# Rescheduling one software-pipelined transformer-layer turn: PSUM bank assignment, engine instruction order, and activation-table preloading

A Trainium2 kernel in raw Bass, reviewed for correctness before it was run.

## The reference

~~~python
import numpy as np
import jax
import jax.numpy as jnp
def _softmax(x, axis=-1):
    return jax.nn.softmax(x, axis=axis)
def _gelu(x):
    return jax.nn.gelu(x, approximate=True)
def _silu(x):
    return jax.nn.silu(x)
def _sigmoid(x):
    return jax.nn.sigmoid(x)
def _layernorm(x, axis=-1, eps=1e-05):
    m = jnp.mean(x, axis=axis, keepdims=True)
    v = jnp.var(x, axis=axis, keepdims=True)
    return (x - m) / jnp.sqrt(v + eps)
def _scatter_add(tgt, idx, src, axis=0):
    return tgt.at[idx].add(src)
def _segment_sum(src, seg, n):
    return jax.ops.segment_sum(src, seg, n)
kernel_name = 'mk_pixart_seq_d1_seqx_r4_6361f2'
def setup_inputs(seed: int=0):
    np.random.seed(seed)
    _w = jnp.asarray
    def _rec_inputs():
        import jax
        import jax.numpy as jnp
        _rk = jax.random.key(seed)
        x = -0.0002928 + 1 * jax.random.normal(jax.random.fold_in(_rk, 1), (32, 256, 256), jnp.float32)
        _lenS = 256 - jax.random.randint(jax.random.fold_in(_rk, 7), (32,), 0, max(1, 256 // 4) + 1, jnp.int32)
        _lenS2 = 77 - jax.random.randint(jax.random.fold_in(_rk, 8), (32,), 0, max(1, 77 // 4) + 1, jnp.int32)
        cond_1024 = 0.000887014 + 1.03683 * jax.random.normal(jax.random.fold_in(_rk, 11), (32, 256), jnp.float32)
        _ctx_1024P = jax.random.normal(jax.random.fold_in(_rk, 12), (32, 16, 256), jnp.float32)
        _ctx_1024c = jax.random.dirichlet(jax.random.fold_in(_rk, 512), 0.3 * jnp.ones((16,), jnp.float32), (32, 77))
        _ctx_1024t = jnp.einsum('bsk,bkd->bsd', _ctx_1024c, _ctx_1024P)
        _ctx_1024t = _ctx_1024t * jax.lax.rsqrt(jnp.mean(jnp.square(_ctx_1024t)) + 1e-12) * 0.953939
        ctx_1024 = 0.00086875 + 0.999764 * (_ctx_1024t + 0.3 * jax.random.normal(jax.random.fold_in(_rk, 612), (32, 77, 256), jnp.float32))
        return (x, cond_1024, ctx_1024)
    x, cond_1024, ctx_1024 = _rec_inputs()
    def _L0_xcond_setup():
        import jax, jax.numpy as jnp
        import numpy as np
        import math
        D_MODEL = 256
        N_HEADS = 16
        HEAD_DIM = D_MODEL // N_HEADS
        D_FF = 1024
        EPS = 1e-05
        ROPE_BASE = 10000.0
        def _rope(t):
            L, Dh = (t.shape[1], t.shape[-1])
            half = Dh // 2
            inv_freq = 1.0 / ROPE_BASE ** (jnp.arange(half, dtype=t.dtype) / half)
            ang = jnp.arange(L, dtype=t.dtype)[:, None] * inv_freq[None, :]
            cos = jnp.cos(ang)[None, :, None, :]
            sin = jnp.sin(ang)[None, :, None, :]
            t1, t2 = (t[..., :half], t[..., half:])
            return jnp.concatenate([t1 * cos - t2 * sin, t2 * cos + t1 * sin], axis=-1)
        def _adaln(x, emb, w, b):
            e = emb[:, 0, :]
            gb = e @ w.T + b
            gamma, beta = jnp.split(gb, 2, axis=-1)
            mu = x.mean(-1, keepdims=True)
            var = x.var(-1, keepdims=True)
            xn = (x - mu) * jax.lax.rsqrt(var + EPS)
            return xn * (1.0 + gamma[:, None, :]) + beta[:, None, :]
        def _attn(q, k, v):
            scale = 1.0 / math.sqrt(HEAD_DIM)
            scores = jnp.einsum('bqhd,bkhd->bhqk', q, k) * scale
            w = jax.nn.softmax(scores, axis=-1)
            out = jnp.einsum('bhqk,bkhd->bqhd', w, v)
            B, Lq = (out.shape[0], out.shape[1])
            return out.reshape(B, Lq, D_MODEL)
        key = jax.random.key(seed)
        ks = jax.random.split(key, 24)
        s = 0.02
        inp = {'x': jax.random.normal(ks[0], (2, 512, D_MODEL), jnp.float32), 'noise_emb': jax.random.normal(ks[1], (2, 1, D_MODEL), jnp.float32), 'context': jax.random.normal(ks[2], (2, 256, D_MODEL), jnp.float32), 'ln1_w': jax.random.normal(ks[3], (2 * D_MODEL, D_MODEL), jnp.float32) * s, 'ln1_b': jax.random.normal(ks[4], (2 * D_MODEL,), jnp.float32) * s, 'ln2_w': jax.random.normal(ks[5], (2 * D_MODEL, D_MODEL), jnp.float32) * s, 'ln2_b': jax.random.normal(ks[6], (2 * D_MODEL,), jnp.float32) * s, 'ln3_w': jax.random.normal(ks[7], (2 * D_MODEL, D_MODEL), jnp.float32) * s, 'ln3_b': jax.random.normal(ks[8], (2 * D_MODEL,), jnp.float32) * s, 'qkv_w': jax.random.normal(ks[9], (3 * D_MODEL, D_MODEL), jnp.float32) * s, 'sa_out_w': jax.random.normal(ks[10], (D_MODEL, D_MODEL), jnp.float32) * s, 'q_w': jax.random.normal(ks[11], (D_MODEL, D_MODEL), jnp.float32) * s, 'k_w': jax.random.normal(ks[12], (D_MODEL, D_MODEL), jnp.float32) * s, 'v_w': jax.random.normal(ks[13], (D_MODEL, D_MODEL), jnp.float32) * s, 'ca_out_w': jax.random.normal(ks[14], (D_MODEL, D_MODEL), jnp.float32) * s, 'ffn_w1': jax.random.normal(ks[15], (D_FF, D_MODEL), jnp.float32) * s, 'ffn_b1': jax.random.normal(ks[16], (D_FF,), jnp.float32) * s, 'ffn_w2': jax.random.normal(ks[17], (D_MODEL, D_FF), jnp.float32) * s, 'ffn_b2': jax.random.normal(ks[18], (D_MODEL,), jnp.float32) * s}
        return inp
    _L0_xcond_all = _L0_xcond_setup()
    _L0_xcond_in = {k: v for k, v in _L0_xcond_all.items() if k in ('ln1_w', 'ln1_b', 'ln2_w', 'ln2_b', 'ln3_w', 'ln3_b', 'qkv_w', 'sa_out_w', 'q_w', 'k_w', 'v_w', 'ca_out_w', 'ffn_w1', 'ffn_b1', 'ffn_w2', 'ffn_b2')}
    del _L0_xcond_all
    return {'x': x, 'cond_1024': cond_1024, 'ctx_1024': ctx_1024, 'L0_xcond_ln1_w': _L0_xcond_in['ln1_w'], 'L0_xcond_ln1_b': _L0_xcond_in['ln1_b'], 'L0_xcond_ln2_w': _L0_xcond_in['ln2_w'], 'L0_xcond_ln2_b': _L0_xcond_in['ln2_b'], 'L0_xcond_ln3_w': _L0_xcond_in['ln3_w'], 'L0_xcond_ln3_b': _L0_xcond_in['ln3_b'], 'L0_xcond_qkv_w': _L0_xcond_in['qkv_w'], 'L0_xcond_sa_out_w': _L0_xcond_in['sa_out_w'], 'L0_xcond_q_w': _L0_xcond_in['q_w'], 'L0_xcond_k_w': _L0_xcond_in['k_w'], 'L0_xcond_v_w': _L0_xcond_in['v_w'], 'L0_xcond_ca_out_w': _L0_xcond_in['ca_out_w'], 'L0_xcond_ffn_w1': _L0_xcond_in['ffn_w1'], 'L0_xcond_ffn_b1': _L0_xcond_in['ffn_b1'], 'L0_xcond_ffn_w2': _L0_xcond_in['ffn_w2'], 'L0_xcond_ffn_b2': _L0_xcond_in['ffn_b2']}
def reference(x, cond_1024, ctx_1024, L0_xcond_ln1_w, L0_xcond_ln1_b, L0_xcond_ln2_w, L0_xcond_ln2_b, L0_xcond_ln3_w, L0_xcond_ln3_b, L0_xcond_qkv_w, L0_xcond_sa_out_w, L0_xcond_q_w, L0_xcond_k_w, L0_xcond_v_w, L0_xcond_ca_out_w, L0_xcond_ffn_w1, L0_xcond_ffn_b1, L0_xcond_ffn_w2, L0_xcond_ffn_b2):
    import jax
    import jax.numpy as jnp
    def _L0_xcond_ref(x, noise_emb, context, ln1_w, ln1_b, ln2_w, ln2_b, ln3_w, ln3_b, qkv_w, sa_out_w, q_w, k_w, v_w, ca_out_w, ffn_w1, ffn_b1, ffn_w2, ffn_b2):
        import jax, jax.numpy as jnp
        import numpy as np
        import math
        D_MODEL = 256
        N_HEADS = 16
        HEAD_DIM = D_MODEL // N_HEADS
        D_FF = 1024
        EPS = 1e-05
        ROPE_BASE = 10000.0
        def _rope(t):
            L, Dh = (t.shape[1], t.shape[-1])
            half = Dh // 2
            inv_freq = 1.0 / ROPE_BASE ** (jnp.arange(half, dtype=t.dtype) / half)
            ang = jnp.arange(L, dtype=t.dtype)[:, None] * inv_freq[None, :]
            cos = jnp.cos(ang)[None, :, None, :]
            sin = jnp.sin(ang)[None, :, None, :]
            t1, t2 = (t[..., :half], t[..., half:])
            return jnp.concatenate([t1 * cos - t2 * sin, t2 * cos + t1 * sin], axis=-1)
        def _adaln(x, emb, w, b):
            e = emb[:, 0, :]
            gb = e @ w.T + b
            gamma, beta = jnp.split(gb, 2, axis=-1)
            mu = x.mean(-1, keepdims=True)
            var = x.var(-1, keepdims=True)
            xn = (x - mu) * jax.lax.rsqrt(var + EPS)
            return xn * (1.0 + gamma[:, None, :]) + beta[:, None, :]
        def _attn(q, k, v):
            scale = 1.0 / math.sqrt(HEAD_DIM)
            scores = jnp.einsum('bqhd,bkhd->bhqk', q, k) * scale
            w = jax.nn.softmax(scores, axis=-1)
            out = jnp.einsum('bhqk,bkhd->bqhd', w, v)
            B, Lq = (out.shape[0], out.shape[1])
            return out.reshape(B, Lq, D_MODEL)
        B, L, D = x.shape
        L_ctx = context.shape[1]
        res = x
        xn = _adaln(x, noise_emb, ln1_w, ln1_b)
        qkv = xn @ qkv_w.T
        q, k, v = jnp.split(qkv, 3, axis=-1)
        q = _rope(q.reshape(B, L, N_HEADS, HEAD_DIM))
        k = _rope(k.reshape(B, L, N_HEADS, HEAD_DIM))
        v = v.reshape(B, L, N_HEADS, HEAD_DIM)
        sa = _attn(q, k, v) @ sa_out_w.T
        x = res + sa
        res = x
        xn = _adaln(x, noise_emb, ln2_w, ln2_b)
        q = _rope((xn @ q_w.T).reshape(B, L, N_HEADS, HEAD_DIM))
        k = _rope((context @ k_w.T).reshape(B, L_ctx, N_HEADS, HEAD_DIM))
        v = (context @ v_w.T).reshape(B, L_ctx, N_HEADS, HEAD_DIM)
        ca = _attn(q, k, v) @ ca_out_w.T
        x = res + ca
        res = x
        xn = _adaln(x, noise_emb, ln3_w, ln3_b)
        h = jax.nn.gelu(xn @ ffn_w1.T + ffn_b1, approximate=False)
        x = res + (h @ ffn_w2.T + ffn_b2)
        return x
    x = _L0_xcond_ref(x, cond_1024[:, None, :], ctx_1024, L0_xcond_ln1_w, L0_xcond_ln1_b, L0_xcond_ln2_w, L0_xcond_ln2_b, L0_xcond_ln3_w, L0_xcond_ln3_b, L0_xcond_qkv_w, L0_xcond_sa_out_w, L0_xcond_q_w, L0_xcond_k_w, L0_xcond_v_w, L0_xcond_ca_out_w, L0_xcond_ffn_w1, L0_xcond_ffn_b1, L0_xcond_ffn_w2, L0_xcond_ffn_b2)
    return x
_drawn_inputs = setup_inputs
def setup_inputs(seed=0):
    import zlib
    import numpy as np
    out = dict(_drawn_inputs(seed))
    spreads = {}
    factors = {'L0_xcond_ln1_b': 29.496,
     'L0_xcond_ln2_w': 8.0,
     'L0_xcond_ln2_b': 8.0,
     'L0_xcond_ln3_b': 8.0,
     'L0_xcond_q_w': 8.0,
     'L0_xcond_k_w': 8.0,
     'L0_xcond_ffn_b1': 7.608,
     'L0_xcond_ffn_b2': 2.889}
    for name, (base, spread) in spreads.items():
        noise = np.random.default_rng([zlib.crc32(name.encode()), seed]).standard_normal(out[name].shape)
        drawn = base * np.exp(spread * noise) if base else spread * noise
        out[name] = jnp.asarray(drawn.astype(out[name].dtype))
    for name, factor in factors.items():
        out[name] = (out[name] * factor).astype(out[name].dtype)
    return out
~~~

## The kernel before

This version passed the check below.

Parts that the change does not touch are left out, as marked.

~~~python
from contextlib import ExitStack
import concourse.bass as bass
from concourse import mybir
B, L, D, H, DH, DFF, LC = 32, 256, 256, 16, 16, 1024, 77
P = 128
NT = L // P
NC = D // P
NF = DFF // P
NPAIR = H // 2
SROW = P // 2
NS = 3 * DH
NSM = NS + 2
VW = 32
GRP = P // VW
NG = H // GRP
LCE = LC + LC % 2
EPS = 1e-5
SCALE = 1.0 / DH ** 0.5
A_STACKS = NPAIR
B_STACKS = NPAIR // 2 + 2
A_MAX, B_MAX = NT * NPAIR, NT * NPAIR // 2
A_EXP, B_EXP = H, H // 2
NSLOT = 8
PHASE = {"L": 2, "N": 1, "A": 0, "B": -1, "T": -2, "F": -3}
FIRST_LOOP, END_LOOP = 4, B - 2
# ... lines 26 to 78 left out
def layer_kernel(nc, x, ctx, cond_t, rope, wqkv, wsa, wq, wkv, wca, w1, w2, lnw, lnb, b1, b2, out):
    f32, f32r = mybir.dt.float32, mybir.dt.float32r
    ALU, ACT, AX = mybir.AluOpType, mybir.ActivationFunctionType, mybir.AxisListType
    x_d = x.rearrange("b (t p) d -> b p t d", p=P)
    out_d = out.rearrange("b (t p) d -> b p t d", p=P)
    with ExitStack() as es:
        def sb(name, shape, dt=f32):
            return es.enter_context(nc.sbuf_tensor(name, shape, dt))
        def sem(name):
            return es.enter_context(nc.semaphore(name))
        def event(name, per, inc=1):
            return Event(sem(name), per, inc, HELD)
        names = [("qkv", NC * 3 * D, wqkv), ("sa", NC * D, wsa), ("q", NC * D, wq), ("kv", NC * 2 * D, wkv),
                 ("w1", NC * DFF, w1), ("w2", NF * D, w2), ("ca", NC * D, wca)]
        w_at, total = {}, 0
        for n, cols, _ in names:
            w_at[n] = (total, cols)
            total += cols
        w_hi, w_lo = sb("w_hi", [P, total], f32r), sb("w_lo", [P, total], f32r)
        def weight(name, chunks):
            a, cols = w_at[name]
            return (w_hi[:, a:a + cols].rearrange("p (c n) -> p c n", c=chunks),
                    w_lo[:, a:a + cols].rearrange("p (c n) -> p c n", c=chunks))
        ident, ident_r = sb("ident", [P, P]), sb("ident_r", [P, P], f32r)
        rope_t = sb("rope_t", [P, NT, 3, 8])
        gb = sb("gb", [P, 3, 4, B])
        lnb_t = sb("lnb_t", [P, 12])
        b1_t, b2_t = sb("b1_t", [P, NF]), sb("b2_t", [P, D])
        minus_half = sb("minus_half", [P, NT])
        fence = {s: sb(f"fence_{s}", [P, 1]) for s in "ABC"}
        pool_fence = sb("pool_fence", [P, 32])
        cond_s = sb("cond_s", [P, NC, B])
        x_in, xa, xt, xc = (sb(n, [P, NT, D]) for n in ("x_in", "xa", "xt", "xc"))
        ctx_in = sb("ctx_in", [LC, D])
        xn = {"A": sb("xn_A", [P, NT, D]), "B": sb("xn_BC", [P, NT, D])}
        xn["C"] = xn["B"]
        stats = {s: sb(f"stats_{s}", [P, NT, 6]) for s in "ABC"}
        mv = {s: sb(f"mv_{s}", [P, NT, 2]) for s in "ABC"}
        ve = {s: sb(f"ve_{s}", [P, NT]) for s in "ABC"}
        rstd = {s: sb(f"rstd_{s}", [P, NT]) for s in "ABC"}
        t_f = sb("t_f", [P, NC, L])
        t_hi = {s: sb(f"t_hi_{s}", [P, NC, L], f32r) for s in "ABC"}
        t_lo = {s: sb(f"t_lo_{s}", [P, NC, L], f32r) for s in "ABC"}
        c_hi, c_lo = sb("c_hi", [P, NC, LC], f32r), sb("c_lo", [P, NC, LC], f32r)
        rot_c = sb("rot_c", [P, NT, 2 * D])
        rot_s = sb("rot_s", [P, 2 * D])
        rk_c, rk_s = sb("rk_c", [LC, D]), sb("rk_s", [LC, D])
        q_nat = sb("q_nat", [P, NT, H, SROW], f32r)
        k_nat = sb("k_nat", [P, NT, H, SROW], f32r)
        q_st = {s: sb(f"q_st_{s}", [P, NPAIR, L], f32r) for s in "AB"}
        k_st_a = sb("k_st_a", [P, NPAIR, L], f32r)
        k_st_b = sb("k_st_b", [P, NPAIR, 2, P], f32r)
        v_a = sb("v_a", [P, NT, H, VW])
        v_b = sb("v_b", [LC, H, VW])
        mx = {s: sb(f"mx_{s}", [P, NT, H]) for s in "AB"}
        nm = {s: sb(f"nm_{s}", [P, NT, 2, 2, NPAIR], f32r) for s in "AB"}
        m_rows_t = sb("m_rows_t", [4 * H, L], f32r)
        m_t = {"A": m_rows_t[0:2 * H, :], "B": m_rows_t[2 * H:4 * H, :]}
# ... lines 137 to 139 left out
        o_n = sb("o_n", [P, NT, D])
        o_hi, o_lo = sb("o_hi", [P, NC, L], f32r), sb("o_lo", [P, NC, L], f32r)
        h_f = sb("h_f", [P, 2, 2 * L])
        h_hi, h_lo = sb("h_hi", [P, NF, L], f32r), sb("h_lo", [P, NF, L], f32r)
        psum = {}
        for name in ("gen", "maxs", "exps", "pvs"):
            pair = es.enter_context(nc.psum_tensor(name, [P, 2 * 512], f32))
# ... lines 147 to 151 left out
        HELD = (w_hi_ready, 1)
# ... lines 153 to 157 left out
        rstd_done, xn_done, ln_t = (per_layer(n, "ABC", k) for n, k in (("rstd", 1), ("xn", NT), ("lnT", 1)))
        t_done, thi_done, tlo_done = (per_layer(n, "ABC", k) for n, k in (("t", NC), ("thi", 1), ("tlo", 1)))
        ctx_t, ctx_hi, ctx_lo = event("ctx_t", 1), event("ctx_hi", 1), event("ctx_lo", 1)
        a_proj, b_kv, b_q = event("a_proj", NT + 1), event("b_kv", 1), event("b_q", 1)
        v_ready = per_layer("v", "AB", 1)
        TILES = {"A": NT, "B": NT + 1}
        cos_done, sin_done = (per_layer(n, "AB", TILES) for n in ("cos", "sin"))
        rot_done = per_layer("rot", "AB", {s: 2 * n for s, n in TILES.items()})
        PIECES = {"A": 2 * NT, "B": NT + 1}
        nhi_done = per_layer("nhi", "AB", PIECES)
        nlo_done = per_layer("nlo", "AB", PIECES)
        STACKS, MAXES, EXPS = ({"A": a, "B": b} for a, b in ((A_STACKS, B_STACKS), (A_MAX, B_MAX), (A_EXP, B_EXP)))
        st_t = per_layer("stT", "AB", STACKS)
        qst_done = per_layer("qst", "AB", NPAIR // 2)
        kst_done = per_layer("kst", "AB", NPAIR // 2)
        score, mx_done = per_layer("score", "AB", MAXES), per_layer("mx", "AB", MAXES)
        nmhi_done, nm_done = per_layer("nmhi", "AB", NT), per_layer("nm", "AB", NT)
        m_tr, m_copied, m_rows = (per_layer(n, "AB", 1) for n in ("mT", "mcopy", "mrows"))
        m_rows = {s: Event(e.sem, 2, 16, HELD) for s, e in m_rows.items()}
        shifted, p_done = per_layer("shifted", "AB", EXPS), per_layer("p", "AB", EXPS)
        pv, o_copied = per_layer("pv", "AB", NG), per_layer("ocopy", "AB", 2)
        o_nat, rden_done, on_done = (per_layer(n, "AB", NT) for n in ("onat", "rden", "on"))
        o_tr, ohi_done, olo_done = (per_layer(n, "AB", 1) for n in ("oT", "ohi", "olo"))
        proj_out = per_layer("proj", "ABC", 1)
        res_done = per_layer("res", "ABC", 1)
        f1, gelu_done = event("f1", NF // 2), event("gelu", NF)
        hhi_done, hlo_done = event("hhi", NF // 2), event("hlo", NF // 2)
        bank_uses = [("Fout", ("gen", 0), res_done["C"], 1),
                     ("BlnT", ("gen", 1), t_done["B"], NC),
                     ("NlnT", ("gen", 1), t_done["A"], NC),
                     ("Bkv", ("gen", 1), v_ready["B"], 1)]
        for k in range(NPAIR // 2):
            bank_uses += [(f"Aqst{k}", ("exps", 0), qst_done["A"], k + 1),
                          (f"Akst{k}", ("exps", 1), kst_done["A"], k + 1)]
        bank_uses += [(f"Ascore{k}", ("maxs", k % 2), mx_done["A"], k + 1) for k in range(A_MAX)]
        bank_uses += [(f"Tshift{k}", ("exps", k % 2), p_done["B"], k + 1) for k in range(B_EXP)]
        bank_uses += [(f"Tpv{k}", ("pvs", k), o_copied["B"], k + 1) for k in range(2)]
        bank_uses += [("AmT", ("maxs", 0), m_copied["A"], 1),
                      ("Ton0", ("exps", 0), on_done["B"], 1), ("Ton1", ("exps", 1), on_done["B"], 2),
                      ("Bq", ("pvs", 0), sin_done["B"], NT + 1),
                      ("ToT", ("maxs", 1), olo_done["B"], 1),
                      ("Tout", ("maxs", 0), res_done["B"], 1)]
        bank_uses += [(f"Ashift{k}", ("exps", k % 2), p_done["A"], k + 1) for k in range(A_EXP)]
        bank_uses += [(f"Apv{k}", ("pvs", k), o_copied["A"], k + 1) for k in range(2)]
        bank_uses += [(f"Bkst{k}", ("gen", k % 2), kst_done["B"], 2 * k + 2) for k in range(2)]
        bank_uses += [(f"Bqst{k}", ("gen", k % 2), qst_done["B"], k + 1) for k in range(NPAIR // 2)]
        bank_uses += [("ActxT", ("maxs", 1), ctx_lo, 1)]
        bank_uses += [(f"Bscore{k}", ("maxs", k % 2), mx_done["B"], k + 1) for k in range(B_MAX)]
        bank_uses += [("TlnT", ("gen", 0), t_done["C"], NC),
                      ("Nqk0", ("gen", 1), sin_done["A"], 1), ("Nqk1", ("gen", 0), sin_done["A"], 2),
                      ("BmT", ("maxs", 0), m_copied["B"], 1)]
        bank_uses += [(f"Tf{k}", ("maxs", 1 - k % 2), gelu_done, 2 * k + 2) for k in range(NF // 2)]
        bank_uses += [("Aon0", ("exps", 0), on_done["A"], 1), ("Aon1", ("exps", 1), on_done["A"], 2),
                      ("AoT", ("exps", 0), olo_done["A"], 1),
                      ("Aout", ("exps", 1), res_done["A"], 1),
                      ("Nv", ("gen", 1), v_ready["A"], 1)]
        bank_of = {name: where for name, where, _, _ in bank_uses}
        def bank(name):
            return psum[bank_of[name]]
        def halves(t):
            return t[:].rearrange("p c n -> p (c n)")
        block = es.enter_context(nc.Block())
        @block.sync
        def _(sp):
            def const(dst, src):
                sp.dma_start(dst, src).then_inc(ld_const, 16)
            const(cond_s[:], cond_t.rearrange("(c p) b -> p c b", p=P))
            for k, t in enumerate((rot_c, o_st, h_f)):
                const(t[:].rearrange("p a b -> p (a b)").rearrange("p (c n) -> p c n", c=NC),
                      lnw[k].rearrange("(c p) n -> p c n", p=P))
            const(lnb_t[:], lnb)
# ... lines 229 to 238 left out
            def max_rows(bt, s):
                sp.wait_ge(*m_copied[s].at(bt))
                for par in range(2):
                    row, r0 = SROW * par + NS, 2 * par * NPAIR
                    sp.dma_start(q_st[s][row:row + 2, :, :].bitcast(f32),
                                 m_t[s][r0:r0 + 2 * NPAIR, :].bitcast(f32)).then_inc(m_rows[s].sem, 16)
            @of_batch
            def load_input(bt):
# ... lines 247 to 249 left out
            def store(bt):
                sp.wait_ge(*res_done["C"].at(bt))
                sp.dma_start(out_d[bt.times(1)], xc[:]).then_inc(out_stored.sem, 16)
            @of_batch
# ... lines 254 to 267 left out
        def _(pool):
# ... lines 269 to 271 left out
            g.memset(ident[:], 0.0).then_inc(pool_zeroed, 1)
            g.memset(minus_half[:], -0.5).then_inc(const_ready, 1)
            g.memset(v_a_ht[:, :, DH:VW], 0.0).then_inc(pool_zeroed, 1)
            g.memset(v_b[:, :, DH:VW], 0.0).then_inc(pool_zeroed, 1)
# ... lines 276 to 293 left out
            def power(bt, s):
                pool.wait_ge(*var_done[s].at(bt))
                pool.wait_ge(*xn_done[s].at(bt + -1))
                g.tensor_tensor(rstd[s][:], ve[s][:], minus_half[:], ALU.pow).then_inc(rstd_done[s].sem, 1)
            @of_batch
            def residual_and_bias(bt):
                pool.wait_ge(*xn_done["C"].at(bt))
                pool.wait_ge(*out_stored.at(bt + -1))
                g.tensor_tensor(xc[:], xt[:], b2_t[:, None, :].to_broadcast([P, NT, D]), ALU.add)\
                    .then_inc(xc_made.sem, 1)
            @of_batch
            def move_residual(bt):
                pool.wait_ge(*xn_done["B"].at(bt))
                pool.wait_ge(*xc_made.at(bt + -1))
                g.tensor_tensor(pool_fence[:, 0:1], minus_half[:, 0:1], minus_half[:, 0:1], ALU.mult)
                g.tensor_copy(xt[:], xa[:]).then_inc(xt_copied.sem, 1)
            @of_batch
            def gelu_low(bt, k):
# ... lines 312 to 322 left out
                gelu_low(T, 1)
                power(A, "B")
                gelu_low(T, 2)
                gelu_low(T, 3)
            run_turns(pool, [], body)
        @block.scalar
        def _(act):
            s_ = nc.scalar
            t_use = Reuse(HELD, [("B", 0, tlo_done["B"], 1), ("N", 0, tlo_done["A"], 1), ("T", 0, tlo_done["C"], 1)])
            p_use = Reuse(HELD, [(f"T{k}", k, pv["B"], k // 2 + 1) for k in range(B_EXP)]
                          + [(f"A{h}", h % NSLOT, pv["A"], h // GRP + 1) for h in range(A_EXP)])
            o_use = Reuse(HELD, [(f"T{k}", k, o_nat["B"], NT) for k in range(2)]
                          + [(f"A{k}", k, o_nat["A"], NT) for k in range(2)])
            oh_use = Reuse(HELD, [("T", 0, proj_out["B"], 1), ("A", 0, proj_out["A"], 1)])
            nat_use = Reuse(HELD, [("B", 0, st_t["B"], B_STACKS), ("N", 0, st_t["A"], A_STACKS)])
            h_use = Reuse(HELD, [(f"T{k}", k % 2, hlo_done, k + 1) for k in range(NF // 2)])
            def column(ln, c, bt):
                return gb[:, ln, c, bt.off:bt.off + 1] if bt.reg is None else gb[:, ln, c, bass.ds(bt.times(1), 1)]
            @of_batch
            def modulate(bt, phase, s):
                ln = "ABC".index(s)
                act.wait_ge(*ln_t[s].at(bt))
                act.wait_ge(*t_use.before(phase, bt))
                for c in range(NC):
                    s_.activation(t_f[:, c, :], bank(phase + "lnT")[:, c * L:(c + 1) * L], ACT.Identity,
                                  scale=column(ln, c, bt), bias=column(ln, NC + c, bt)).then_inc(t_done[s].sem, 1)
            @of_batch
            def context_high(bt):
                act.wait_ge(*ctx_t.at(bt))
                act.wait_ge(*b_kv.at(bt + -1))
                s_.activation(halves(c_hi), bank("ActxT")[:, 0:NC * LC], ACT.Copy).then_inc(ctx_hi.sem, 1)
            @of_batch
            def values_self(bt):
                act.wait_ge(*a_proj.at(bt, NT + 1))
                act.wait_ge(*pv["A"].at(bt + -1))
                s_.activation(v_a[:].rearrange("p t h w -> p (t h) w")[:, :, 0:DH],
                              bank("Nv").rearrange("p (a d) -> p a d", d=DH), ACT.Copy).then_inc(v_ready["A"].sem, 1)
            @of_batch
            def values_cross(bt):
                act.wait_ge(*b_kv.at(bt))
                act.wait_ge(*sin_done["B"].at(bt, 1))
                act.wait_ge(*pv["B"].at(bt + -1))
                s_.activation(v_b[:, :, 0:DH], bank("Bkv")[0:LC, D:2 * D].rearrange("p (h d) -> p h d", d=DH),
                              ACT.Copy).then_inc(v_ready["B"].sem, 1)
            def stack_high(s, src, dst, blocks):
                out_ = dst[:, :, 0:NS].rearrange("p h (b d) -> p h b d", d=DH)[:, :, blocks, :]
                s_.activation(out_, src.rearrange("p (h d) -> p h d", d=DH)[:, :, None, :]
                              .to_broadcast([out_.shape[0], H, 2, DH]), ACT.Copy).then_inc(nhi_done[s].sem, 1)
            @of_batch
# ... lines 372 to 377 left out
            @of_batch
            def stack_high_cross(bt, k):
                act.wait_ge(*rot_done["B"].at(bt, 2 * k + 2))
                if k == 0:
# ... lines 382 to 386 left out
            def stacks_self(bt, k):
                act.wait_ge(*st_t["A"].at(bt, 2 * k + 1))
                if k == 0:
                    act.wait_ge(*shifted["A"].at(bt + -1))
                s_.activation(q_st["A"][:, 2 * k:2 * k + 2, :], bank(f"Aqst{k}").rearrange("p (a n) -> p a n", a=2),
                              ACT.Copy).then_inc(qst_done["A"].sem, 1)
                act.wait_ge(*st_t["A"].at(bt, 2 * k + 2))
                s_.activation(k_st_a[:, 2 * k:2 * k + 2, :], bank(f"Akst{k}").rearrange("p (a n) -> p a n", a=2),
                              ACT.Copy).then_inc(kst_done["A"].sem, 1)
            @of_batch
            def stack_q_cross(bt, k):
                act.wait_ge(*st_t["B"].at(bt, 2 + k + 1))
                if k == 0:
                    act.wait_ge(*shifted["B"].at(bt + -1))
                s_.activation(q_st["B"][:, 2 * k:2 * k + 2, :], bank(f"Bqst{k}").rearrange("p (a n) -> p a n", a=2),
                              ACT.Copy).then_inc(qst_done["B"].sem, 1)
            @of_batch
            def max_rows(bt, s):
                act.wait_ge(*m_tr[s].at(bt))
                act.wait_ge(*m_rows[s].at(bt + -1))
                s_.activation(m_t[s], bank(s + "mT")[0:2 * H, 0:L], ACT.Copy).then_inc(m_copied[s].sem, 1)
            @of_batch
            def exps(bt, phase, s, k, rows):
                act.wait_ge(*shifted[s].at(bt, k + 1))
                act.wait_ge(*p_use.before(f"{phase}{k}", bt))
                s_.activation(probs[0:rows, k % NSLOT, :], bank(f"{phase}shift{k}")[0:rows, :], ACT.Exp,
                              scale=SCALE).then_inc(p_done[s].sem, 1)
            @of_batch
            def outputs(bt, phase, s, k):
                act.wait_ge(*pv[s].at(bt, 2 * k + 2))
                act.wait_ge(*o_use.before(f"{phase}{k}", bt))
                s_.activation(o_st[:, k, :], bank(f"{phase}pv{k}"), ACT.Copy).then_inc(o_copied[s].sem, 1)
            @of_batch
            def output_high(bt, phase, s):
                act.wait_ge(*o_tr[s].at(bt))
                act.wait_ge(*oh_use.before(phase, bt))
                s_.activation(halves(o_hi), bank(phase + "oT"), ACT.Copy).then_inc(ohi_done[s].sem, 1)
            @of_batch
            def gelu(bt, k):
                act.wait_ge(*f1.at(bt, k + 1))
                act.wait_ge(*h_use.before(f"T{k}", bt))
                for j in range(2):
                    s_.activation(h_f[:, k % 2, j * L:(j + 1) * L], bank(f"Tf{k}")[:, j * L:(j + 1) * L],
                                  ACT.Gelu, bias=b1_t[:, 2 * k + j:2 * k + j + 1]).then_inc(gelu_done.sem, 1)
            act.wait_ge(gb_ready, 12)
            act.wait_ge(const_ready, 5)
            act.wait_ge(w_lo_ready, len(names))
            def body(L_, N, A, B_, T, F):
                stacks_self(A, 0)
                stacks_self(A, 1)
                stacks_self(A, 2)
                modulate(B_, "B", "B")
                stacks_self(A, 3)
                exps(T, "T", "B", 0, LC)
                exps(T, "T", "B", 1, LC)
                exps(T, "T", "B", 2, LC)
                exps(T, "T", "B", 3, LC)
                modulate(N, "N", "A")
                exps(T, "T", "B", 4, LC)
                exps(T, "T", "B", 5, LC)
                outputs(T, "T", "B", 0)
                exps(T, "T", "B", 6, LC)
                exps(T, "T", "B", 7, LC)
                outputs(T, "T", "B", 1)
                max_rows(A, "A")
                stack_high_cross(B_, 0)
                values_cross(B_)
                stack_high_cross(B_, 1)
                output_high(T, "T", "B")
                for h in range(A_EXP):
                    exps(A, "A", "A", h, P)
                    if h == 2:
                        stack_high_cross(B_, 2)
                    if 5 <= h < 9:
                        stack_q_cross(B_, h - 5)
                    if h == 9:
                        context_high(A)
                    if h == 11:
                        outputs(A, "A", "A", 0)
                    if h == 12:
                        modulate(T, "T", "C")
                outputs(A, "A", "A", 1)
                max_rows(B_, "B")
                gelu(T, 0)
                stacks_high_self(N, 0)
                gelu(T, 1)
                output_high(A, "A", "A")
                stacks_high_self(N, 1)
                gelu(T, 2)
                values_self(N)
                gelu(T, 3)
            run_turns(act, [t_use, p_use, o_use, oh_use, h_use, nat_use], body)
        @block.vector
        def _(dve):
            v = nc.vector
            for k, (n, cols, _) in enumerate(names):
                a = w_at[n][0]
                dve.wait_ge(ld_w[k % 2], 16 * (k // 2 + 1))
                stage = probs[:, 4 * (k % 2):4 * (k % 2) + 4, :].rearrange("p a b -> p (a b)")[:, 0:cols]
                v.tensor_copy(w_hi[:, a:a + cols], stage).then_inc(w_hi_ready, 1)
                if k == 0:
                    dve.wait_ge(gb_product, 1)
                    for m in range(12):
                        v.tensor_scalar(gb[:, m // 4, m % 4, :], psum["gen", 0][:, m * B:(m + 1) * B],
                                        lnb_t[:, m:m + 1], 1.0 if m % 4 < NC else 0.0, ALU.add, ALU.add)\
                            .then_inc(gb_ready, 1)
            dve.wait_ge(gb_ready, 12)
# ... lines 494 to 502 left out
            @of_batch
            def split_norm(bt, s):
                dve.wait_ge(*t_done[s].at(bt))
                dve.wait_ge(*norm_used[s].at(bt + -1))
                v.tensor_copy(t_hi[s][:], t_f[:]).then_inc(thi_done[s].sem, 1)
# ... lines 508 to 511 left out
            def context_low(bt):
                dve.wait_ge(*ctx_hi.at(bt))
                dve.wait_ge(*b_kv.at(bt + -1))
                v.tensor_tensor(halves(c_lo), bank("ActxT")[:, 0:NC * LC], halves(c_hi).bitcast(f32), ALU.subtract)\
                    .then_inc(ctx_lo.sem, 1)
            def rotation(s, bt, k, src, cos_out, sin_out, t, rows):
# ... lines 518 to 523 left out
                v.tensor_tensor(cv, sv, cosv, ALU.mult).then_inc(cos_done[s].sem, 1)
                v.tensor_tensor(ov, sv, sinv, ALU.mult).then_inc(sin_done[s].sem, 1)
                dve.wait_ge(*sin_done[s].at(bt, k + 1))
                for half in range(2):
                    v.tensor_tensor(cv[:, :, half, :], cv[:, :, half, :], ov[:, :, 1 - half, :], ALU.add)\
# ... lines 529 to 539 left out
            @of_batch
            def rotate_cross_q(bt, t):
                if t == 0:
                    dve.wait_ge(*b_q.at(bt))
# ... lines 544 to 556 left out
            @of_batch
            def stack_low_cross(bt, k):
                if k == 0:
                    dve.wait_ge(*nat_use.before("B", bt))
# ... lines 561 to 564 left out
            def stack_k_cross(bt, k):
# ... lines 566 to 568 left out
                for par in range(2):
                    r = slice(SROW * par, SROW * (par + 1))
                    v.tensor_copy(k_st_b[r, 4 * k:4 * k + 4, par, 0:LC],
                                  bank(f"Bkst{k}")[r, :].rearrange("p (a n) -> p a n", a=4)[:, :, 0:LC])\
                        .then_inc(kst_done["B"].sem, 1)
            @of_batch
            def statistics(bt, s, src, ready):
                dve.wait_ge(*ready.at(bt))
                for t in range(NT):
                    v.bn_stats(stats[s][:, t, :], src[:, t, :]).then_inc(stat_done[s].sem, 1)
            @of_batch
            def variance(bt, s):
                dve.wait_ge(*stat_done[s].at(bt))
                v.memset(fence[s][:], 0.0)
# ... lines 583 to 637 left out
                    .then_inc(olo_done[s].sem, 1)
            @of_batch
            def residual(bt, phase, s, acc, there):
                dve.wait_ge(*proj_out[s].at(bt))
                dve.wait_ge(*there.at(bt))
                v.tensor_tensor(halves(acc), bank(phase + "out"), halves(acc), ALU.add).then_inc(res_done[s].sem, 1)
            @of_batch
            def gelu_high(bt, k):
                dve.wait_ge(*gelu_done.at(bt, 2 * k + 2))
                if k == 0:
                    dve.wait_ge(*proj_out["C"].at(bt + -1))
                v.tensor_copy(h_hi[:, 2 * k:2 * k + 2, :],
                              h_f[:, k % 2, :].rearrange("p (c n) -> p c n", c=2)).then_inc(hhi_done.sem, 1)
            def body(L_, N, A, B_, T, F):
                for k in range(A_MAX):
                    maxima_self(A, k)
                    if k == 5:
                        split_norm(B_, "B")
                    if k == NPAIR - 1:
                        negate(A, "A", 0)
                negate(A, "A", 1)
                rotate_cross_k(B_)
                divide(T, "T", "B", 0)
                divide(T, "T", "B", 1)
                rotate_cross_q(B_, 0)
                output_low(T, "T", "B")
                rotate_cross_q(B_, 1)
                stack_low_cross(B_, 0)
                residual(T, "T", "B", xt, xt_copied)
                residual(F, "F", "C", xc, xc_made)
                stack_low_cross(B_, 1)
                statistics(T, "C", xt, res_done["B"])
                stack_low_cross(B_, 2)
                variance(T, "C")
                split_norm(N, "A")
                normalise(T, "T", "C", xt)
                stack_k_cross(B_, 0)
                stack_k_cross(B_, 1)
                statistics(L_, "A", x_in, x_loaded)
                variance(L_, "A")
                context_low(A)
                normalise(L_, "L", "A", x_in)
                for k in range(B_MAX):
                    maxima_cross(B_, k)
                    if k % (NPAIR // 2) == NPAIR // 2 - 1:
                        negate(B_, "B", k // (NPAIR // 2))
                split_norm(T, "C")
                rotate_self(N, 0)
                divide(A, "A", "A", 0)
                divide(A, "A", "A", 1)
                rotate_self(N, 1)
                gelu_high(T, 0)
                stacks_low_self(N, 0)
# ... lines 691 to 693 left out
                residual(A, "A", "A", xa, xa_loaded)
                statistics(A, "B", xa, res_done["A"])
                variance(A, "B")
                gelu_high(T, 2)
                normalise(A, "A", "B", xa)
# ... lines 699 to 701 left out
        def _(pe):
            mm, tr = nc.tensor.matmul, nc.tensor.transpose
            wqkv_, wsa_, wq_, wkv_, wca_, w1_ = (weight(n, NC) for n in ("qkv", "sa", "q", "kv", "ca", "w1"))
            w2_ = weight("w2", NF)
            bank_use = Reuse(HELD, bank_uses)
            def fill(name, bt):
                pe.wait_ge(*bank_use.before(name, bt))
# ... lines 709 to 714 left out
            def three(xh, xl, w, xs, ws):
                wh, wl = w
                return [(x_[:, c, xs], w_[:, c, ws]) for c in range(NC) for x_, w_ in ((xh, wh), (xl, wh), (xh, wl))]
            def by_tiles(o, xh, xl, w, ws):
                for t in range(NT):
# ... lines 720 to 736 left out
            @of_batch
            def project_qk(bt, t):
                if t == 0:
                    pe.wait_ge(*tlo_done["A"].at(bt))
# ... lines 741 to 771 left out
            @of_batch
            def stacks_cross_q(bt, k):
                if k == 0:
                    pe.wait_ge(*nlo_done["B"].at(bt))
# ... lines 776 to 794 left out
            def scores_self(bt, k):
                t, pair, par = k // NPAIR, 2 * (k % NPAIR // 2), k % 2
                if t == 0 and par == 0:
                    pe.wait_ge(*qst_done["A"].at(bt, k // 2 + 1))
                    pe.wait_ge(*kst_done["A"].at(bt, k // 2 + 1))
                o = fill(f"Ascore{k}", bt)
                r = slice(SROW * par, SROW * par + NS)
# ... lines 802 to 805 left out
            @of_batch
            def scores_cross(bt, k):
                t, c = k // (NPAIR // 2), k % (NPAIR // 2)
                if t == 0:
                    pe.wait_ge(*qst_done["B"].at(bt, k + 1))
                    pe.wait_ge(*kst_done["B"].at(bt, 2 * (k // 2) + 2))
                o = fill(f"Bscore{k}", bt)
                for j in range(2):
# ... lines 814 to 853 left out
            def output_natural(bt, phase, s):
                pe.wait_ge(*o_copied[s].at(bt))
                for t in range(NT):
                    o = fill(f"{phase}on{t}", bt)
# ... lines 858 to 862 left out
            def output_transpose(bt, phase, s):
                pe.wait_ge(*on_done[s].at(bt))
                o = fill(phase + "oT", bt)
                for c in range(NC):
                    for t in range(NT):
                        last = tr(o[:, c * L + t * P:c * L + (t + 1) * P], o_n[:, t, c * P:(c + 1) * P], ident[:])
# ... lines 869 to 875 left out
            def hidden(bt, k):
# ... lines 877 to 879 left out
                for j in range(2):
                    f = slice((2 * k + j) * P, (2 * k + j + 1) * P)
                    last = split_product(o[:, j * L:(j + 1) * L],
                                         [(w_[:, c, f], x_[:, c, :]) for c in range(NC)
                                          for w_, x_ in ((w1_[0], t_hi["C"]), (w1_[0], t_lo["C"]),
                                                         (w1_[1], t_hi["C"]))])
                last.then_inc(f1.sem, 1)
            @of_batch
            def feed_forward_out(bt, part):
                o = fill("Fout", bt) if part == 0 else bank("Fout")
                per_tile = A_MAX // NT
# ... lines 891 to 893 left out
                for n, (h_, w_) in enumerate(((h_hi, w2_[0]), (h_lo, w2_[0]), (h_hi, w2_[1]))):
                    last = mm(o[:, t * D:(t + 1) * D], h_[:, f, t * P:(t + 1) * P], w_[:, f, :],
                              start=(f == 0 and n == 0), stop=(f == NF - 1 and n == 2))
                if part == A_MAX - 1:
                    last.then_inc(proj_out["C"].sem, 1)
            pe.wait_ge(ld_const, 8 * 16)
            for m in range(12):
                w = (rot_c, o_st, h_f)[m // 4][:].rearrange("p a b -> p (a b)").rearrange("p (c n) -> p c n", c=NC)
                for c in range(NC):
                    last = mm(psum["gen", 0][:, m * B:(m + 1) * B], w[:, c, (m % 4) * P:(m % 4 + 1) * P],
                              cond_s[:, c, :], start=(c == 0), stop=(c == NC - 1))
            last.then_inc(gb_product, 1)
            pe.wait_ge(gb_ready, 12)
            pe.wait_ge(const_ready, 5)
            pe.wait_ge(w_lo_ready, len(names))
            def body(L_, N, A, B_, T, F):
                stacks_self(A, 0)
                feed_forward_out(F, 0)
                stacks_self(A, 1)
                feed_forward_out(F, 1)
                for k in range(A_MAX):
                    scores_self(A, k)
                    if k < 5:
                        feed_forward_out(F, k + 2)
                    if k == 1:
                        stacks_self(A, 2)
                        norm_transpose(B_, "B", "B")
                    if k == 3:
                        stacks_self(A, 3)
                    if 5 <= k < 5 + B_EXP:
                        shifted_cross(T, k - 5)
                    if k == 9:
                        norm_transpose(N, "N", "A")
                    if k >= 8 and k % 2 == 0:
                        weighted(T, "T", "B", (k - 8) // 2)
                    if k == 13:
                        project_context(B_)
                feed_forward_out(F, 7)
                feed_forward_out(F, 8)
                max_transpose(A, "A")
                output_natural(T, "T", "B")
                project_q(B_)
                output_transpose(T, "T", "B")
                for part in range(9, 14):
                    feed_forward_out(F, part)
                for h in range(A_EXP):
                    shifted_self(A, h)
                    if h == 1:
                        feed_forward_out(F, 14)
                        feed_forward_out(F, 15)
                        output_product(T, "T", "B")
                    if h % GRP == 1 and h > GRP:
                        weighted(A, "A", "A", h // GRP - 1)
                    if h == 4:
                        stacks_cross_k(B_, 0)
                        stacks_cross_k(B_, 1)
                    if 5 <= h < 9:
                        stacks_cross_q(B_, h - 5)
                    if h == 7:
                        context_transpose(A)
                    if 9 <= h < 13:
                        scores_cross(B_, 2 * (h - 9))
                        scores_cross(B_, 2 * (h - 9) + 1)
                    if h == 10:
                        norm_transpose(T, "T", "C")
                    if h == 13:
                        project_qk(N, 0)
                    if h == 15:
                        project_qk(N, 1)
                weighted(A, "A", "A", NG - 1)
                max_transpose(B_, "B")
                hidden(T, 0)
                output_natural(A, "A", "A")
                hidden(T, 1)
                output_transpose(A, "A", "A")
                project_v(N)
                hidden(T, 2)
                output_product(A, "A", "A")
                hidden(T, 3)
            run_turns(pe, [bank_use], body)
_OUT = ((B, L, D), "float32")
def kernel(**inputs):
    import numpy as np
    import concourse.bacc as bacc
    from concourse.bass_utils import run_bass_kernel_spmd
# ... lines 979 to 995 left out
    for name, a in arrays.items():
        a = np.ascontiguousarray(a)
        host[f"in_{name}"] = a
        args.append(nc.dram_tensor(f"in_{name}", a.shape, mybir.dt.from_np(a.dtype), kind="ExternalInput").ap())
    args.append(nc.dram_tensor("out_x", _OUT[0], mybir.dt.float32, kind="ExternalOutput").ap())
# ... lines 1001 to 1004 left out
~~~

## The change

The change shortens the critical path of a steady-state turn. It moves the cross-attention stacks from both `gen` banks to `gen` 0 and `pvs` 1, so `gen` 1 is free for the first self q/k projection at `h == 3`. The vector engine splits the next batch's normalised input inside the self-maxima loop and groups the cross-rotation and low-part work. Feed-forward parts fill early PE gaps, and two one-column activations load the Exp and Gelu tables before they are needed.

~~~diff
--- before.py
+++ after.py
@@ -105,8 +105,9 @@
         lnb_t = sb("lnb_t", [P, 12])
         b1_t, b2_t = sb("b1_t", [P, NF]), sb("b2_t", [P, D])
         minus_half = sb("minus_half", [P, NT])
         fence = {s: sb(f"fence_{s}", [P, 1]) for s in "ABC"}
+        act_fence = sb("act_fence", [P, 1])
         pool_fence = sb("pool_fence", [P, 32])
         cond_s = sb("cond_s", [P, NC, B])
         x_in, xa, xt, xc = (sb(n, [P, NT, D]) for n in ("x_in", "xa", "xt", "xc"))
         ctx_in = sb("ctx_in", [LC, D])
@@ -197,15 +198,18 @@
                       ("Bq", ("pvs", 0), sin_done["B"], NT + 1),
                       ("ToT", ("maxs", 1), olo_done["B"], 1),
                       ("Tout", ("maxs", 0), res_done["B"], 1)]
         bank_uses += [(f"Ashift{k}", ("exps", k % 2), p_done["A"], k + 1) for k in range(A_EXP)]
-        bank_uses += [(f"Apv{k}", ("pvs", k), o_copied["A"], k + 1) for k in range(2)]
-        bank_uses += [(f"Bkst{k}", ("gen", k % 2), kst_done["B"], 2 * k + 2) for k in range(2)]
-        bank_uses += [(f"Bqst{k}", ("gen", k % 2), qst_done["B"], k + 1) for k in range(NPAIR // 2)]
+        bank_uses += [("Apv0", ("pvs", 0), o_copied["A"], 1)]
+        bank_uses += [("Nqk0", ("gen", 1), sin_done["A"], 1)]
+        b_stack_banks = (("gen", 0), ("pvs", 1))
+        bank_uses += [(f"Bkst{k}", b_stack_banks[k % 2], kst_done["B"], 2 * k + 2) for k in range(2)]
+        bank_uses += [(f"Bqst{k}", b_stack_banks[k % 2], qst_done["B"], k + 1) for k in range(NPAIR // 2)]
         bank_uses += [("ActxT", ("maxs", 1), ctx_lo, 1)]
         bank_uses += [(f"Bscore{k}", ("maxs", k % 2), mx_done["B"], k + 1) for k in range(B_MAX)]
-        bank_uses += [("TlnT", ("gen", 0), t_done["C"], NC),
-                      ("Nqk0", ("gen", 1), sin_done["A"], 1), ("Nqk1", ("gen", 0), sin_done["A"], 2),
+        bank_uses += [("Apv1", ("pvs", 1), o_copied["A"], 2),
+                      ("TlnT", ("gen", 0), t_done["C"], NC),
+                      ("Nqk1", ("gen", 0), sin_done["A"], 2),
                       ("BmT", ("maxs", 0), m_copied["B"], 1)]
         bank_uses += [(f"Tf{k}", ("maxs", 1 - k % 2), gelu_done, 2 * k + 2) for k in range(NF // 2)]
         bank_uses += [("Aon0", ("exps", 0), on_done["A"], 1), ("Aon1", ("exps", 1), on_done["A"], 2),
                       ("AoT", ("exps", 0), olo_done["A"], 1),
@@ -337,8 +341,10 @@
             nat_use = Reuse(HELD, [("B", 0, st_t["B"], B_STACKS), ("N", 0, st_t["A"], A_STACKS)])
             h_use = Reuse(HELD, [(f"T{k}", k % 2, hlo_done, k + 1) for k in range(NF // 2)])
             def column(ln, c, bt):
                 return gb[:, ln, c, bt.off:bt.off + 1] if bt.reg is None else gb[:, ln, c, bass.ds(bt.times(1), 1)]
+            def load_table(function):
+                s_.activation(act_fence[:], minus_half[:, 0:1], function)
             @of_batch
             def modulate(bt, phase, s):
                 ln = "ABC".index(s)
                 act.wait_ge(*ln_t[s].at(bt))
@@ -433,8 +439,9 @@
             act.wait_ge(w_lo_ready, len(names))
             def body(L_, N, A, B_, T, F):
                 stacks_self(A, 0)
                 stacks_self(A, 1)
+                load_table(ACT.Exp)
                 stacks_self(A, 2)
                 modulate(B_, "B", "B")
                 stacks_self(A, 3)
                 exps(T, "T", "B", 0, LC)
@@ -452,20 +459,20 @@
                 stack_high_cross(B_, 0)
                 values_cross(B_)
                 stack_high_cross(B_, 1)
                 output_high(T, "T", "B")
+                stack_high_cross(B_, 2)
                 for h in range(A_EXP):
                     exps(A, "A", "A", h, P)
-                    if h == 2:
-                        stack_high_cross(B_, 2)
-                    if 5 <= h < 9:
-                        stack_q_cross(B_, h - 5)
+                    if 6 <= h < 10:
+                        stack_q_cross(B_, h - 6)
                     if h == 9:
                         context_high(A)
                     if h == 11:
                         outputs(A, "A", "A", 0)
                     if h == 12:
                         modulate(T, "T", "C")
+                load_table(ACT.Gelu)
                 outputs(A, "A", "A", 1)
                 max_rows(B_, "B")
                 gelu(T, 0)
                 stacks_high_self(N, 0)
@@ -652,25 +659,25 @@
                 for k in range(A_MAX):
                     maxima_self(A, k)
                     if k == 5:
                         split_norm(B_, "B")
+                    if k == 12:
+                        split_norm(N, "A")
                     if k == NPAIR - 1:
                         negate(A, "A", 0)
                 negate(A, "A", 1)
                 rotate_cross_k(B_)
                 divide(T, "T", "B", 0)
                 divide(T, "T", "B", 1)
                 rotate_cross_q(B_, 0)
+                rotate_cross_q(B_, 1)
                 output_low(T, "T", "B")
-                rotate_cross_q(B_, 1)
-                stack_low_cross(B_, 0)
+                for k in range(NT + 1):
+                    stack_low_cross(B_, k)
                 residual(T, "T", "B", xt, xt_copied)
+                statistics(T, "C", xt, res_done["B"])
+                variance(T, "C")
                 residual(F, "F", "C", xc, xc_made)
-                stack_low_cross(B_, 1)
-                statistics(T, "C", xt, res_done["B"])
-                stack_low_cross(B_, 2)
-                variance(T, "C")
-                split_norm(N, "A")
                 normalise(T, "T", "C", xt)
                 stack_k_cross(B_, 0)
                 stack_k_cross(B_, 1)
                 statistics(L_, "A", x_in, x_loaded)
@@ -908,14 +915,15 @@
             pe.wait_ge(w_lo_ready, len(names))
             def body(L_, N, A, B_, T, F):
                 stacks_self(A, 0)
                 feed_forward_out(F, 0)
+                feed_forward_out(F, 1)
+                feed_forward_out(F, 2)
                 stacks_self(A, 1)
-                feed_forward_out(F, 1)
                 for k in range(A_MAX):
                     scores_self(A, k)
                     if k < 5:
-                        feed_forward_out(F, k + 2)
+                        feed_forward_out(F, k + 3)
                     if k == 1:
                         stacks_self(A, 2)
                         norm_transpose(B_, "B", "B")
                     if k == 3:
@@ -925,11 +933,10 @@
                     if k == 9:
                         norm_transpose(N, "N", "A")
                     if k >= 8 and k % 2 == 0:
                         weighted(T, "T", "B", (k - 8) // 2)
-                    if k == 13:
+                    if k == 15:
                         project_context(B_)
-                feed_forward_out(F, 7)
                 feed_forward_out(F, 8)
                 max_transpose(A, "A")
                 output_natural(T, "T", "B")
                 project_q(B_)
@@ -943,22 +950,22 @@
                         feed_forward_out(F, 15)
                         output_product(T, "T", "B")
                     if h % GRP == 1 and h > GRP:
                         weighted(A, "A", "A", h // GRP - 1)
+                    if h == 3:
+                        project_qk(N, 0)
                     if h == 4:
                         stacks_cross_k(B_, 0)
                         stacks_cross_k(B_, 1)
-                    if 5 <= h < 9:
-                        stacks_cross_q(B_, h - 5)
+                    if 6 <= h < 10:
+                        stacks_cross_q(B_, h - 6)
                     if h == 7:
                         context_transpose(A)
-                    if 9 <= h < 13:
-                        scores_cross(B_, 2 * (h - 9))
-                        scores_cross(B_, 2 * (h - 9) + 1)
+                    if 10 <= h < 14:
+                        scores_cross(B_, 2 * (h - 10))
+                        scores_cross(B_, 2 * (h - 10) + 1)
                     if h == 10:
                         norm_transpose(T, "T", "C")
-                    if h == 13:
-                        project_qk(N, 0)
                     if h == 15:
                         project_qk(N, 1)
                 weighted(A, "A", "A", NG - 1)
                 max_transpose(B_, "B")
~~~

## The check

The check is the build for the chip, then a run in the instruction-level simulator with its race detector on. The run must end, and the outputs must be finite and agree with the reference within bounds. The ways it can end:

A. it passes
B. a data race: two accesses to the same memory (SBUF, PSUM or DRAM) that nothing orders, a PSUM bank conflict among them
C. a semaphore race: a wait that different increments can meet, or an increment or clear that is not ordered with a wait and can change what the wait sees
D. deadlock or hang: instructions wait on each other for ever, whether the build finds the cycle, the simulator stops, or the run times out
E. NaN or inf turns up in an output or on the way
F. wrong values: finite, but they differ from the reference by more than the check allows
G. a read of memory that was never written or still holds another tile's data, or an access out of bounds
H. the build refuses the kernel: no space, an operand or instruction that the hardware rules do not allow, or a check of the builder such as low-precision accumulation
I. the chip stops the program with an error

## The review, before the run

**Bank order against PE order.** `Reuse` takes each bank's last user of a turn from list order, so each touched bank's last user in PE issue order must be listed last; the lists are compared whole.
- `gen` 0: Fout (last part at h=1), Bkst0 (h=4), Bqst0 (h=6), Bqst2 (h=8), TlnT (h=10), Nqk1 (h=15). The list matches.
- `gen` 1: BlnT (k=1), NlnT (k=9), Bkv (k=15), Nqk0 (h=3), Nv (end). The list matches.
- `pvs` 0: Tpv0, Bq, Apv0 (h=5, 9). The list matches.
- `pvs` 1: Tpv1 (k=12, 14), Bkst1 (h=4), Bqst1 (h=7), Bqst3 (h=9), Apv1 (h=13 and after the loop). Splitting Apv0 from Apv1 in the list is what makes this match.

**Release counts.**
- Bqst0 waits for `kst_done["B"]` 2 and Bqst1 for 4. `stack_k_cross` gives two increments per call.
- Bqst2 and Bqst3 wait for `qst_done` 1 and 2. TlnT waits for 3 and Apv1 for 4.
- Bkv has two readers. Its release `v_ready["B"]` covers both, because `values_cross` waits for `sin_done["B"].at(bt, 1)`.
- No foreign matmul enters `gen` 0 during Fout, or `pvs` 1 between `weighted(A, .., 2)` and `weighted(A, .., 3)`. By the Trainium skill's page on PSUM, a foreign start flag there would clear accumulation bits.

**Coverage of parts.** `feed_forward_out` runs 0–2, 3–7, 8, 9–13, 14, 15, each once. `stack_low_cross` still runs 0–2 and `stack_q_cross` 0–3. Increment totals do not change.

**Deadlock.**
- `split_norm(N)` at k=12 needs `modulate(N)`. That needs `exps(T,3)` (PE k=8), NlnT (PE k=9) and `tlo_done["B"]` (DVE k=5). PE reaches k=9 with only `mx_done` 8, so there is no cycle.
- `project_qk(N,0)` at h=3 needs `tlo_done["A"]` and `values_cross`, both earlier.
- Bkst0 at h=4 needs `residual(F)`, now after `variance(T)`. That chain needs `output_product(T)`, issued at h=1.
- `output_low(T)` now follows `rotate_cross_q(B_, 1)`, which needs only `b_q`. PE issues `project_q` before `output_transpose`.
- `stack_high_cross(B_, 2)` before the Exp loop needs `rot_done` 6, already on its way. `stack_q_cross(k)` after `exps(6+k)` pairs with PE `h = 6+k`.
- Bscore1 needs `ctx_lo`. Its producer `context_low` waits for `context_high`, which follows `exps(9)`, and PE reaches the score at h=10.

**Vector-engine adjacency.**
- `statistics(T)` now directly follows `residual(T)`, but waits for `res_done["B"]`. The A phase already uses the same pattern.
- Back-to-back `rotate_cross_q` calls already occurred in the first B turn, where T is absent.

**Shared buffers.** `t_f` keeps its B, N, T order through `t_use`. `t_hi_A` and `t_lo_A` are rewritten only after `norm_used` of the previous batch.

**Space.** The visible tensors, plus an estimate for the elided ones, total about 207 KiB per partition. The Trainium skill's page on SBUF gives about 208 KiB usable. A one-column tile should fit.

**Numerics.** exp and gelu of -0.5 are finite and `act_fence` is never read. `minus_half` is ordered by `act.wait_ge(const_ready, 5)`. No arithmetic changes.

**Least trusted place.** `load_table` is not wrapped in `of_batch`, so it runs in every turn, including fill and drain.
- In a steady turn the two writes of `act_fence` are separated by a chain: `exps(T)` to PE `weighted` to the `pv` wait in `outputs(T)`. The return path goes through `stacks_high_self` and `st_t`.
- In the first turn only L is live. The scalar engine then issues the Exp write, the Gelu write and the next turn's Exp write with no semaphore between them.
- These are writes by one in-order engine to a location nobody reads, so the value cannot matter. A detector that demands a semaphore for every same-engine overlap would still report it.
- The kernel waits on its own semaphores for same-engine read-after-write, as with `sin_done` in `rotation`. Nothing visible shows that bare write-after-write on one engine is rejected.

Chances: A 0.56, B 0.30, C 0.02, D 0.05, E 0.01, F 0.02, G 0.01, H 0.02, I 0.01.

Forecast: A

## The result

The version failed with a data race.

~~~text
RaceCondition: Single-core race (core 0)
WRITE(act_fence) without proper synchronization with prior op WRITE(act_fence) which is Activation instruction #1, but this WRITE is only synchronized with Activation instructions through #0.
Prior Instruction I-455 : ACT Activation wait:S[w_lo_ready]>=7 out=[dt.float32@act_fence_set:[[1, 128], [1, 1]]] in=[dt.float32@minus_half_set:[[2, 128], [1, 1]], 0, 1, 0] func=ActivationFunctionType.Exp 
Current Instruction I-456 : ACT Activation out=[dt.float32@act_fence_set:[[1, 128], [1, 1]]] in=[dt.float32@minus_half_set:[[2, 128], [1, 1]], 0, 1, 0] func=ActivationFunctionType.Gelu 
~~~

## The repair

A later version passed the same check. Against the failing version:

~~~diff
--- before.py
+++ after.py
@@ -175,18 +175,19 @@
         nmhi_done, nm_done = per_layer("nmhi", "AB", NT), per_layer("nm", "AB", NT)
         m_tr, m_copied, m_rows = (per_layer(n, "AB", 1) for n in ("mT", "mcopy", "mrows"))
         m_rows = {s: Event(e.sem, 2, 16, HELD) for s, e in m_rows.items()}
         shifted, p_done = per_layer("shifted", "AB", EXPS), per_layer("p", "AB", EXPS)
         pv, o_copied = per_layer("pv", "AB", NG), per_layer("ocopy", "AB", 2)
         o_nat, rden_done, on_done = (per_layer(n, "AB", NT) for n in ("onat", "rden", "on"))
         o_tr, ohi_done, olo_done = (per_layer(n, "AB", 1) for n in ("oT", "ohi", "olo"))
         proj_out = per_layer("proj", "ABC", 1)
         res_done = per_layer("res", "ABC", 1)
+        table_loaded = event("table_loaded", 2)
         f1, gelu_done = event("f1", NF // 2), event("gelu", NF)
         hhi_done, hlo_done = event("hhi", NF // 2), event("hlo", NF // 2)
         bank_uses = [("Fout", ("gen", 0), res_done["C"], 1),
                      ("BlnT", ("gen", 1), t_done["B"], NC),
                      ("NlnT", ("gen", 1), t_done["A"], NC),
                      ("Bkv", ("gen", 1), v_ready["B"], 1)]
         for k in range(NPAIR // 2):
             bank_uses += [(f"Aqst{k}", ("exps", 0), qst_done["A"], k + 1),
                           (f"Akst{k}", ("exps", 1), kst_done["A"], k + 1)]
@@ -336,20 +337,22 @@
             p_use = Reuse(HELD, [(f"T{k}", k, pv["B"], k // 2 + 1) for k in range(B_EXP)]
                           + [(f"A{h}", h % NSLOT, pv["A"], h // GRP + 1) for h in range(A_EXP)])
             o_use = Reuse(HELD, [(f"T{k}", k, o_nat["B"], NT) for k in range(2)]
                           + [(f"A{k}", k, o_nat["A"], NT) for k in range(2)])
             oh_use = Reuse(HELD, [("T", 0, proj_out["B"], 1), ("A", 0, proj_out["A"], 1)])
             nat_use = Reuse(HELD, [("B", 0, st_t["B"], B_STACKS), ("N", 0, st_t["A"], A_STACKS)])
             h_use = Reuse(HELD, [(f"T{k}", k % 2, hlo_done, k + 1) for k in range(NF // 2)])
             def column(ln, c, bt):
                 return gb[:, ln, c, bt.off:bt.off + 1] if bt.reg is None else gb[:, ln, c, bass.ds(bt.times(1), 1)]
-            def load_table(function):
-                s_.activation(act_fence[:], minus_half[:, 0:1], function)
+            @of_batch
+            def load_table(bt, k, function):
+                act.wait_ge(*table_loaded.at(bt, k))
+                s_.activation(act_fence[:], minus_half[:, 0:1], function).then_inc(table_loaded.sem, 1)
             @of_batch
             def modulate(bt, phase, s):
                 ln = "ABC".index(s)
                 act.wait_ge(*ln_t[s].at(bt))
                 act.wait_ge(*t_use.before(phase, bt))
                 for c in range(NC):
                     s_.activation(t_f[:, c, :], bank(phase + "lnT")[:, c * L:(c + 1) * L], ACT.Identity,
                                   scale=column(ln, c, bt), bias=column(ln, NC + c, bt)).then_inc(t_done[s].sem, 1)
             @of_batch
@@ -434,19 +437,19 @@
                 for j in range(2):
                     s_.activation(h_f[:, k % 2, j * L:(j + 1) * L], bank(f"Tf{k}")[:, j * L:(j + 1) * L],
                                   ACT.Gelu, bias=b1_t[:, 2 * k + j:2 * k + j + 1]).then_inc(gelu_done.sem, 1)
             act.wait_ge(gb_ready, 12)
             act.wait_ge(const_ready, 5)
             act.wait_ge(w_lo_ready, len(names))
             def body(L_, N, A, B_, T, F):
                 stacks_self(A, 0)
                 stacks_self(A, 1)
-                load_table(ACT.Exp)
+                load_table(T, 0, ACT.Exp)
                 stacks_self(A, 2)
                 modulate(B_, "B", "B")
                 stacks_self(A, 3)
                 exps(T, "T", "B", 0, LC)
                 exps(T, "T", "B", 1, LC)
                 exps(T, "T", "B", 2, LC)
                 exps(T, "T", "B", 3, LC)
                 modulate(N, "N", "A")
                 exps(T, "T", "B", 4, LC)
@@ -465,19 +468,19 @@
                     exps(A, "A", "A", h, P)
                     if 6 <= h < 10:
                         stack_q_cross(B_, h - 6)
                     if h == 9:
                         context_high(A)
                     if h == 11:
                         outputs(A, "A", "A", 0)
                     if h == 12:
                         modulate(T, "T", "C")
-                load_table(ACT.Gelu)
+                load_table(T, 1, ACT.Gelu)
                 outputs(A, "A", "A", 1)
                 max_rows(B_, "B")
                 gelu(T, 0)
                 stacks_high_self(N, 0)
                 gelu(T, 1)
                 output_high(A, "A", "A")
                 stacks_high_self(N, 1)
                 gelu(T, 2)
                 values_self(N)
~~~

## Which parts matter

Each of these was run through the same check:

- only the part of the repair at lines 184 to 184 (from `f1, gelu_done = event("f1", NF // 2), event("gelu", NF)`) of the failing version: failed with a data race, as before

## Why

The fault is in the new helper and its two calls:

`def load_table(function):`
`s_.activation(act_fence[:], minus_half[:, 0:1], function)`

Both calls write the same one-column tensor `act_fence`. The activation carries no `then_inc` and has no wait of its own. It also lacks `@of_batch`, and its calls, `load_table(ACT.Exp)` and `load_table(ACT.Gelu)`, name no batch, so both are emitted in every turn, including the fill turns.

`PHASE` gives L an offset of 2 and N an offset of 1, so the first turn has only the L stage live. Every other call in the scalar engine's `body` takes N, A, B_ or T. In that turn the scalar stream is therefore the three start-up waits, the Exp write, the Gelu write, and nothing else.

The message fits this exactly.
- I-455 is the Exp activation. It carries `S[w_lo_ready]>=7`, which is the last start-up wait, `act.wait_ge(w_lo_ready, len(names))`, with seven names. It is Activation instruction #1.
- I-456 is the Gelu activation, the very next number, and it has no wait at all.
- No semaphore tells the scalar engine that #1 has finished, so the detector counts it as synchronised only through #0. It reports a write after a write on one engine.

Full turns should hide this pair. There `exps(T, ...)` raises `p_done`, the tensor engine should answer with `pv` (the body of `weighted` is left out), and `outputs(T, ...)` waits for `pv` before the Gelu write. That chain is a side effect of other work and does not exist when T is not live.

The repair has three pieces.
- `table_loaded = event("table_loaded", 2)` declares a semaphore with two increments per batch. The run with only this line failed as before, as expected, because nothing waits on it or raises it.
- The new `load_table` waits on `table_loaded.at(bt, k)` and ends in `.then_inc(table_loaded.sem, 1)`. Going by how `at` is used elsewhere, load `k` of a batch waits for all earlier loads. Each write of `act_fence` then waits for the completion of the one before it.
- `@of_batch` with the calls `load_table(T, 0, ACT.Exp)` and `load_table(T, 1, ACT.Gelu)` ties the helper to batch T. The bare pair should then no longer be emitted in the first turn.

This is a real ordering, not a way of hiding the pair from the detector. No value in the kernel depends on it, though, because nothing reads `act_fence`.

The rest of the change has nothing to do with the failure. The new bank order, the earlier `project_qk(N, 0)`, the moved `split_norm(N, "A")` and the regrouped vector work all stand unaltered in the passing version.

The runs do not separate the wait and increment from the batch gating. With the gating alone, every remaining pair may already be ordered. Exp to Gelu has the `pv` chain. Gelu to the next Exp may be covered by `gelu(T, 2)`, which waits through `h_use` for `hlo_done` of an earlier gelu. That was not run. Giving Exp and Gelu a tensor each, without gating, would probably fail on the Exp write of the next turn; also not run. The bodies of `of_batch`, `Event.at` and `run_turns` are left out, so the exact wait values are inferred from their use.

## On a chip

Probably only the checker objects: the change that introduces `act_fence` is shown whole and nothing in it reads that tensor, so the order of the two writes cannot reach an output. This rests on the code, and on the Trainium skill's PSUM page, which calls the ScalarE queue strict FIFO; no chip run is shown.

## The review in hindsight

The review found the cause and chose another letter. It said that `load_table` is not wrapped in `of_batch`, that in the first turn only L is live, and that the Exp and Gelu writes then have no semaphore between them. That is the failing pair.

Its sentence "These are writes by one in-order engine to a location nobody reads, so the value cannot matter." is right, but it answers whether an output could be wrong. The check also asks whether anything orders the two accesses, and the review did say that a strict detector would report the pair. The step that went wrong is the last one: the review closed with "Nothing visible shows that bare write-after-write on one engine is rejected" and let that absence decide for A.

The code did show same-engine order bought with semaphores. `rotation` has the vector engine wait for its own `sin_done`. `move_residual` has the Pool engine wait for `xc_made`, which Pool itself raises, before it overwrites `xt`, which Pool read in `residual_and_bias`; that is an overwrite, not a read of fresh data. Against these, an activation with neither a wait nor a `then_inc`, repeated on one address, stood out.

The rest of the review agrees with the passing version, which keeps the bank order, release counts and stage order it judged safe.

## What to carry to other kernels

When a change adds a dummy or scratch write to a hand-synchronised kernel, treat its destination like any other buffer: the race detector here reported two scalar-engine writes of one address that no semaphore ordered, even though nothing reads the result. Check such a helper in the fill and drain turns, where the stages whose waits order it by accident may be missing. A helper placed in a pipelined body without the batch gate that its neighbours carry runs in those turns too. Declaring a semaphore does nothing until a wait and an increment use it.
